# A change to a kernel

A Trainium2 kernel in raw Bass. Each change is traced through the code before it is run; then its result is given, and at the end why.

## The inputs

From the reference program:

~~~python
kernel_name = 'mk_early_fusion_d1_tok_img256_r4_9b449a'
~~~

The reference program's inputs, by name, type and shape:

~~~text
x: float32 [128, 64, 64, 1]
txt: float32 [128, 32, 64]
L0_tok_p_w: float32 [3, 32]
L0_tok_p_b: float32 [32]
L0_tok_fw1: float32 [4, 32, 32, 12, 12, 2]
L0_tok_fw2: float32 [4, 32, 32, 12, 12, 2]
L0_tok_w_w: float32 [4, 32, 32]
L0_tok_w_b: float32 [4, 32]
L0_tok_bn_g: float32 [4, 32]
L0_tok_bn_b: float32 [4, 32]
L0_tok_q_w: float32 [32, 1]
L0_tok_q_b: float32 [1]
L0_attn_E: float32 [64, 256]
L0_attn_Dx: float32 [256, 64]
L0_attn_Dy: float32 [256, 64]
L0_ffn_Wr: float32 [64, 8]
L0_ffn_W1s: float32 [64, 256]
L0_ffn_b1s: float32 [256]
L0_ffn_W2s: float32 [256, 64]
L0_ffn_b2s: float32 [64]
L0_ffn_W1p: float32 [8, 64, 256]
L0_ffn_b1p: float32 [8, 256]
L0_ffn_W2p: float32 [8, 256, 64]
L0_ffn_b2p: float32 [8, 64]
~~~

## The kernel

This version passes the check below. Parts that the changes do not touch are left out, as marked.

~~~python
from contextlib import ExitStack
import numpy as np
import concourse.bass as bass
from concourse import mybir
F32 = mybir.dt.float32
ALU = mybir.AluOpType
ACT = mybir.ActivationFunctionType
AX = mybir.AxisListType
P = 128
S = 64
C = 32
G = P // C
PX = S * S
M1 = M2 = 12
KX = 2 * M1
MODES = M1 * M2
HALF = MODES // 2
CH = 512
NCH = PX // CH
NB = 18
# ... lines 21 to 23 left out
ACC = DCZ + 2
def shape_constants():
    f = np.float64
    ang = 2 * np.pi / S
    y = np.arange(S, dtype=f)
    ky = np.arange(M2, dtype=f)
    kx = np.concatenate([np.arange(M1), np.arange(S - M1, S)]).astype(f)
    row = np.zeros((S, 32))
    row[:, 0:M2] = np.cos(ang * np.outer(y, ky))
    row[:, 16:16 + M2] = -np.sin(ang * np.outer(y, ky))
    dfty = np.stack([np.tile(row[32 * t:32 * t + 32], (4, 1)) for t in range(2)], 1)
    wt = np.where(ky == 0, 1.0, 2.0)[:, None] / S
    cy, sy = wt * np.cos(ang * np.outer(ky, y)), -wt * np.sin(ang * np.outer(ky, y))
    inv = np.zeros((32, S))
    for j in range(2):
# ... lines 39 to 45 stand in the diff
            for a2 in range(2):
                for r in range(4):
                    for b in range(4):
                        p, x = 32 * g + 16 * a2 + 4 * r + b, 16 * r + 4 * (2 * s + a2) + b
                        c, sn = np.cos(ang * x * kx), np.sin(ang * x * kx)
                        for k in range(2):
                            cols, part = slice(16 * k, 16 * k + M1), slice(M1 * k, M1 * k + M1)
# ... lines 53 to 68 stand in the diff
    ft = np.fft.fft2(planes.astype(f))[:, kx.astype(int)][..., :M2]
    ft = np.stack([ft.real, ft.imag], 0).reshape(2, 3, 2, M1, 2, 6).transpose(2, 0, 1, 4, 3, 5)
    centred = planes[0:2].astype(f) - planes[0:2].astype(f).mean(axis=(1, 2), keepdims=True)
    wtab = np.zeros((P, ACC))
    low = np.arange(P) < 64
    for n in range(NB):
        for k in range(2):
            wtab[:, Y2 + 2 * n + k] = np.where(low, 0.5, 2.0) if n < 3 else 2.0
            wtab[:, YZ + 2 * n + k] = np.where(low, 2.0, 4.0) if n < 3 else 4.0
    wtab[64:, Y2 + 2 * NB], wtab[64:, YZ + 2 * NB] = 2.0, 4.0
# ... lines 79 to 85 stand in the diff
    return {k: np.ascontiguousarray(v, dtype=np.float32) for k, v in out.items()}
def at_least(eng, sem, value):
    if isinstance(value, int) and value <= 0:
        return
    eng.wait_ge(sem, value)
def walk(eng, n, body, head=2):
# ... lines 92 to 103 left out
def each(n, body):
    for i in range(n):
        body(i, i % 4, i // 4, i == n - 1)
class Semaphores:
    def __init__(self, ctx, nc):
# ... lines 109 to 122 left out
        self.vt_ready = sem("vt_ready")
        self.fy_done = sem("fy_done")
        self.a_ready = sem("a_ready")
        self.t2_done = sem("t2_done")
        self.a2_ready = sem("a2_ready")
        self.fx_done = sem("fx_done")
        self.sp_ready = sem("sp_ready")
# ... lines 130 to 139 left out
        self.ix_done = sem("ix_done")
        self.s_ready = sem("s_ready")
        self.tt_done = sem("tt_done")
        self.t_ready = sem("t_ready")
        self.um_done = sem("um_done")
        self.uo_ready = sem("uo_ready")
# ... lines 146 to 155 left out
        self.hq_ready = sem("hq_ready")
# ... lines 157 to 164 left out
        self.sq_done = sem("sq_done")
        self.zt_done = sem("zt_done")
        self.zed_done = sem("zed_done")
        self.zq_done = sem("zq_done")
        self.yt_ready = sem("yt_ready")
# ... lines 170 to 176 left out
    def __init__(self, eng, sem, base=0):
        self.eng, self.sem, self.base, self.n = eng, sem, base, 0
    def then(self, ins):
        self.n += 1
        ins.then_inc(self.sem, 1)
        self.eng.wait_ge(self.sem, self.base + self.n)
def transform_y(nc, K, ps, vt):
    for t in range(2):
        for a in range(4):
            for g in range(G):
                rows = slice(C * a, C * a + C)
                rhs = vt[rows, g, :].rearrange("p (x t c) -> p t x c", t=2, c=C)[:, t]
                ins = nc.tensor.matmul(ps[C * g:C * g + C, a, :], K["dfty"][rows, t, :], rhs, start=(t == 0), stop=(t == 1))
    return ins
def transform_x(nc, K, ps, at):
    for s in range(2):
        for t in range(2):
            for j in range(2):
                for g in range(G):
                    rows = slice(C * g, C * g + C)
                    ins = nc.tensor.matmul(ps[64 * j:64 * j + 64, g, 0:6 * C], K["dftx"][rows, s, t, :],
# ... lines 198 to 206 stand in the diff
    return nc.vector.transpose(sp[:, g].rearrange("p x k -> p k x"), ps[:, g, 0:6 * C].rearrange("p (c k) -> p k c", k=6))
PIECES = 8
def turn_weights(eng, w_in, done, K, k):
    w, tmp, base = K["mixw"], K["mixtmp"], 3 * PIECES * k
    eng.wait_ge(w_in, 64)
    rows = slice(64 * k + C, 64 * k + 2 * C)
# ... lines 213 to 226 left out
def image_phase(nc, sems, K, images, isp, fw, grid_mid):
    s = sems
    with ExitStack() as ctx:
        px = ctx.enter_context(nc.sbuf_tensor("im_u", [P, PX], F32))
        vt = ctx.enter_context(nc.sbuf_tensor("im_vt", [P, G, 1024], F32))
        at = ctx.enter_context(nc.sbuf_tensor("im_at", [P, 2, C, 32], F32))
        sp = ctx.enter_context(nc.sbuf_tensor("im_sp", [P, G, 32, 6], F32))
        flat = ctx.enter_context(nc.sbuf_tensor("im_flat", [P, PX], F32))
        mid = ctx.enter_context(nc.sbuf_tensor("im_mid", [P, 2, PX], F32))
        junk = ctx.enter_context(nc.sbuf_tensor("im_junk", [P, 2, PX], F32))
        ps = ctx.enter_context(nc.psum_tensor("im_ps", [P, 2, 4, CH], F32))
# ... lines 238 to 240 left out
        def _(eng):
# ... lines 242 to 250 left out
            eng.wait_ge(s.sp_ready, G)
            for j in range(2):
                for k in range(2):
                    for ri in range(2):
                        rows = slice(64 * j + C * ri, 64 * j + C * ri + C)
                        eng.dma_start(isp[k, ri, j].rearrange("(g c) m -> c g m", g=G),
                                      sp[rows, :, 16 * k:16 * k + M1].rearrange("p g x k -> p g (x k)")).then_inc(s.sp_out0, 16)
            eng.wait_ge(s.sp_out0, 128)
        @block.scalar
        def _(act):
            act.wait_ge(s.in_a, 16)
            nc.scalar.activation(junk[:, 1, :], flat[:, :], ACT.Square, accum_out=gram[:, 0:1]).then_inc(s.act_step, 1)
            act.wait_ge(s.act_step, 1)
            nc.scalar.activation(junk[:, 1, :], flat[:, :], ACT.Identity, accum_out=gram[:, 3:4]).then_inc(s.act_step, 1)
        @block.vector
        def _(dve):
            dve.wait_ge(s.u_in0, 16 * 16)
            for half in range(2):
                for g in range(G):
                    turn_pixels(nc, vt, px, half, g).then_inc(s.vt_ready, 1)
            dve.wait_ge(s.fy_done, 1)
            for q in range(2):
                turn_rows(nc, at, ps[:, 0], q).then_inc(s.a2_ready, 1)
            dve.wait_ge(s.fx_done, 1)
            for g in range(G):
                turn_modes(nc, sp, ps[:, 1], g).then_inc(s.sp_ready, 1)
# ... lines 277 to 285 left out
        def _(pe):
            pe.wait_ge(s.vt_ready, 2 * G)
            pe.nop(nofuse=True)
            transform_y(nc, K, ps[:, 0], vt).then_inc(s.fy_done, 1)
# ... lines 290 to 292 left out
def mix_phase(nc, sems, tag, K, B, xsp, ysp, par, layer, first, last, grid_ft):
# ... lines 294 to 296 left out
    with ExitStack() as ctx:
# ... lines 298 to 301 left out
        junk = ctx.enter_context(nc.sbuf_tensor(f"m_j{tag}", [P, 4, CH], F32))
# ... lines 303 to 308 left out
        acc, dc = K["acc"], K["dc"]
# ... lines 310 to 312 left out
        def _(eng):
# ... lines 314 to 323 left out
            if first:
                mix_weights(eng)
                eng.wait_ge(s.s_ready, 3)
                for q in range(2):
                    for k in range(2):
                        for ri in range(2):
                            at = 64 * k + C * ri + 1
# ... lines 331 to 333 left out
            for p in range(NP):
# ... lines 335 to 337 left out
                if first:
                    for k in range(2):
                        for ri in range(2):
                            at = 64 * k + C * ri
# ... lines 342 to 369 left out
        def _(act):
# ... lines 371 to 376 left out
            for n in range(NB):
# ... lines 378 to 385 left out
                nc.scalar.activation(junk[:, 0, lo:CH], yb[:, nb, 0, lo:CH], ACT.Square,
                                     accum_out=acc[:, Y2 + 2 * n:Y2 + 2 * n + 1]).then_inc(s.sq_done, 1)
                if n == 0:
                    nc.scalar.activation(junk[64:P, 0, 0:P], yb[64:P, 0, 0, 0:P], ACT.Square,
                                         accum_out=acc[64:P, Y2 + 2 * NB:Y2 + 2 * NB + 1]).then_inc(s.st_done, 1)
                at_least(act, s.sq_done, 2 * n)
                act.wait_ge(s.ev_v, n + 1)
                nc.scalar.activation(junk[:, 1, :], yx[:, nb, 1], ACT.Square,
                                     accum_out=acc[:, Y2 + 2 * n + 1:Y2 + 2 * n + 2]).then_inc(s.sq_done, 1)
        @block.vector
        def _(dve):
# ... lines 397 to 417 left out
            for n in range(NB):
# ... lines 419 to 427 left out
                product(n, 0, slice(P if n == 0 else 0, CH), slice(0, P), YZ + 2 * n).then_inc(s.zt_done, 1)
                if n == 0:
                    product(n, 0, slice(0, P), slice(64, P), YZ + 2 * NB).then_inc(s.step, 1)
                    ve.tensor_copy(zc[:, :], zb[0:C, 0, 0, 0:P]).then_inc(s.step, 1)
                    dve.wait_ge(s.step, 2)
                    ve.tensor_tensor_reduce(dc[:, :], zc[:, :], zc[:, :], 1.0, 0.0, ALU.mult, ALU.add,
                                            acc[0:C, DCZ + first:DCZ + first + 1]).then_inc(s.step, 1)
                    dve.wait_ge(s.step, 3)
                    ve.tensor_tensor(dc[:, :], zc[:, :], yx[0:C, 0, 0, 0:P], ALU.add).then_inc(s.step, 1)
# ... lines 437 to 440 left out
                product(n, 1, slice(0, CH), slice(0, P), YZ + 2 * n + 1).then_inc(s.zt_done, 1)
                if n == 4:
                    dve.wait_ge(s.zt_done, 10)
                    dve.wait_ge(s.yo_ready, 3)
                    for x in range(1, M1):
                        at = B * ((x - 1) % 4)
                        if x > 4:
                            dve.wait_ge(s.step, x)
                        ve.tensor_tensor_reduce(junk[0:64, 3, at:at + B], yo[0:64, 0, :, x], yo[0:64, 0, :, KX - x], 1.0, 0.0,
                                                ALU.mult, ALU.add, acc[0:64, PAIR + x - 1:PAIR + x]).then_inc(s.step, 1)
        @block.tensor
        def _(pe):
            if first:
# ... lines 454 to 458 left out
                nc.tensor.matmul(zb[:, 1, 0, 0:P], K["lift_px"][:, :], K["wbd"][:, 0, :], start=True, stop=True).then_inc(s.pw_done, 1)
                nc.tensor.matmul(zb[:, 1, 1, 0:4], K["wbd"][:, 0, :], K["lift_st"][:, :], start=True, stop=True).then_inc(s.pw_done, 1)
# ... lines 461 to 467 left out
            for n in range(NB):
                k6, xq, nb = n // 3, n % 3, n % 2
                if n >= 2:
                    pe.wait_ge(s.zt_done, 2 * (n - 1))
                    pe.wait_ge(s.sq_done, 2 * (n - 1))
# ... lines 473 to 476 left out
                for x4 in range(4):
                    x = 4 * xq + x4
                    for j in range(2):
                        for r in range(2):
                            for k in range(2):
                                rows = slice(64 * k, 64 * k + 64)
                                at = 64 * j + C * r
# ... lines 484 to 486 left out
                for j in range(2):
                    for r in range(2):
                        for k in range(2):
                            rows = slice(64 * k + C * r, 64 * k + C * r + C)
                            at = 64 * j + C * r
# ... lines 492 to 494 left out
def norm_vector(nc, dve, s, K, B, n, first, scale_bias, w, t, st, ones, ps):
    ve = nc.vector
    scale, bias = scale_bias
    inv = 1.0 / (B * PX)
    c = Chain(dve, s.step)
    c.then(ve.tensor_tensor(w[:, :], K["acc"][:, :], K["wtab"][:, :], ALU.mult))
    c.then(ve.tensor_reduce(t[:, 0:1], w[:, :], AX.X, ALU.add))
    c.then(ve.bn_stats(st[:, 0:6], K["dc"][:, :]))
    c.then(ve.bn_aggr(st[:, 6:8], st[:, 0:6]))
    if first:
        gram, pst = K["gram"], K["pst"]
        c.then(ve.memset(ones[:, :], 1.0))
        c.then(ve.tensor_tensor(t[:, 1:2], gram[:, 3:4], gram[:, 3:4], ALU.mult))
# ... lines 508 to 514 stand in the diff
    width = 6 if first else 3
    c.then(ve.tensor_copy(t[:, 2:2 + width], ps[:, 0:width]))
    if first:
        c.then(ve.tensor_tensor(t[:, 9:10], pst[:, 0:1], t[:, 5:6], ALU.mult))
        for q in range(2):
            c.then(ve.tensor_tensor(t[:, 10:11], pst[:, 1 + q:2 + q], t[:, 6 + q:7 + q], ALU.mult))
            c.then(ve.scalar_tensor_tensor(out=t[:, 9:10], in0=t[:, 10:11], scalar=2.0, in1=t[:, 9:10],
                                           op0=ALU.mult, op1=ALU.add))
        c.then(ve.tensor_tensor(t[:, 9:10], t[:, 9:10], pst[:, 0:1], ALU.mult))
        c.then(ve.tensor_tensor(t[:, 2:3], t[:, 2:3], t[:, 9:10], ALU.add))
# ... lines 525 to 536 left out
    c.then(ve.scalar_tensor_tensor(out=t[:, 13:14], in0=t[:, 3:4], scalar=1.0 / PX, in1=K["w_b"][:, 0:1],
                                   op0=ALU.mult, op1=ALU.add))
    c.then(ve.tensor_tensor(t[:, 13:14], K["w_b"][:, 0:1], t[:, 13:14], ALU.subtract))
    c.then(ve.tensor_tensor(t[:, 13:14], t[:, 13:14], scale, ALU.mult))
    c.then(ve.tensor_tensor(bias, K["bn_b"][:, 0:1], t[:, 13:14], ALU.add))
    dve.sem_inc(s.aggr, 1)
def norm_tensor(nc, pe, s, K, first, t, st, ones, ps):
# ... lines 544 to 547 left out
    nc.tensor.matmul(ps[:, 1:3], K["groupsum"][0:C, :], st[:, 6:8], start=True, stop=True).then_inc(s.pe_step, 1)
def inverse_x(nc, K, ps, yt, q):
    for t in range(2):
# ... lines 551 to 559 stand in the diff
                               ps[:, 2 * q:2 * q + 2, :].rearrange("p j (c m) -> p c j m", m=16))
def turn_spectrum(nc, yt, ysb):
    return nc.vector.transpose(yt[:, :, :].rearrange("p g (c k) -> p k g c", k=6), ysb)
def field_phase(nc, sems, tag, K, V, ysp, xsp, n, images, fw, layer, scale_bias, rows):
    s = sems
    first, last_layer = images is not None, rows is not None
    scale, bias = scale_bias
    with ExitStack() as ctx:
        v = ctx.enter_context(nc.sbuf_tensor(f"p_v{tag}", [P, 4, PX], F32))
        ysb = ctx.enter_context(nc.sbuf_tensor(f"p_y{tag}", [P, 2, 6, G, 32], F32))
        yt = ctx.enter_context(nc.sbuf_tensor(f"p_yt{tag}", [P, G, 6 * C], F32))
        st = ctx.enter_context(nc.sbuf_tensor(f"p_t{tag}", [P, 2, 32, C], F32))
        ps = ctx.enter_context(nc.psum_tensor(f"p_ps{tag}", [P, 2, 4, CH], F32))
        if last_layer:
            h_img, q_w, q_b = rows
            hb = ctx.enter_context(nc.sbuf_tensor("p_h", [P, 2, 2, CH], F32))
            qbd = ctx.enter_context(nc.sbuf_tensor("p_q", [P, G], F32))
            qb = ctx.enter_context(nc.sbuf_tensor("p_qb", [P, 1], F32))
        else:
# ... lines 579 to 585 stand in the diff
        n_1 = ctx.enter_context(nc.sbuf_tensor(f"n_1{tag}", [P, P], F32))
        far = 0 if last_layer else 1
        u_in, y_in = [s.u_in0, s.u_in1, s.u_in2, s.u_in3], [s.y_in0, s.y_in1]
        u_out, sp_out = [s.u_out0, s.u_out1, s.u_out2, s.u_out3], [s.sp_out0, s.sp_out1]
        hq_out = [s.hq_out0, s.hq_out1]
        loads = 8 if first else 1
        block = ctx.enter_context(nc.Block())
# ... lines 593 to 599 stand in the diff
                                  v[rows, b].rearrange("p (g m) -> p g m", g=G)).then_inc(u_out[b], 16)
            def spectrum(i, e):
                eng.wait_ge(s.sp_ready, G * i + G)
                for j in range(2):
                    for k in range(2):
                        eng.dma_start(xsp[64 * k:64 * k + 64, j, bass.ds(G * i, G)],
                                      sp[64 * j:64 * j + 64, e, :, 16 * k:16 * k + M1].rearrange("p g x k -> p g (x k)"))\
                            .then_inc(sp_out[e], 16)
            def rows_out(i, e):
                eng.wait_ge(s.hq_ready, 2 * i + 2)
                for g in range(G):
# ... lines 611 to 622 stand in the diff
                        eng.dma_start(v[C * g:C * g + 1, b].rearrange("o (a r m) -> o a r m", a=4, r=4), img[g:g + 1])\
                            .then_inc(u_in[b], 16)
                        eng.dma_start(v[C * g + 1:C * g + 4, b], K["grid_px"]).then_inc(u_in[b], 16)
                else:
                    eng.dma_start(v[:, b], V[i]).then_inc(u_in[b], 16)
                if not last_layer and isinstance(i, int) and i < 4:
                    load_weights(eng, s, K, fw, layer + 1, i)
                if last_layer:
                    if not (isinstance(i, int) and i < 3):
                        rows_out(i - 3, (b + 1) % 2)
# ... lines 633 to 640 stand in the diff
                    eng.dma_start(qbd[C * a:C * a + C, a:a + 1], q_w).then_inc(s.const_in, 16)
                eng.dma_start(qb[:, 0:1], q_b.rearrange("(a o) -> a o", o=1).broadcast_to([P, 1])).then_inc(s.const_in, 16)
            each(n, body)
            if last_layer:
                for i in range(n - 3, n):
                    rows_out(i, i % 2)
                eng.wait_ge(s.hq_out0, 32 * n)
                eng.wait_ge(s.hq_out1, 32 * n)
# ... lines 649 to 655 stand in the diff
                for e in range(2):
                    eng.wait_ge(sp_out[e], 32 * n)
        @block.gpsimd
        def _(pool):
            if not last_layer:
                for k in range(2):
# ... lines 662 to 680 stand in the diff
                    act.wait_ge(hq_out[e], 64 * r)
# ... lines 682 to 778 stand in the diff
                    for g in range(G):
# ... lines 780 to 825 stand in the diff
                        at = 1024 * g + CH * half
# ... lines 827 to 858 stand in the diff
    layers = d["w_w"].shape[0]
    def sb(name, shape):
        return ctx.enter_context(nc.sbuf_tensor("k_" + name, shape, F32))
    K = {
        "mixw": sb("mixw", [P, C * MODES, 2]), "mixtmp": sb("mixtmp", [P, C * MODES // PIECES]),
# ... lines 864 to 870 stand in the diff
        K[name] = sb(name, list(d[name].shape))
    K["grid_px"] = d["grid_px"]
    sb_t = sb("scale_bias", [P, 2])
# ... lines 874 to 922 left out
    ve = nc.vector
# ... lines 924 to 928 left out
    chain.then(ve.scalar_tensor_tensor(out=w[:, 1], in0=w[:, 1], scalar=0.25, in1=w[:, 1], op0=ALU.mult, op1=ALU.mult))
# ... lines 930 to 933 left out
def token_norm_phase(nc, sems, W, h_img, txt, d, le_dram):
    s = sems
    h = W["e"]
    T, B, D = h.shape
    halves = (slice(0, B // 2), slice(B // 2, B))
    with ExitStack() as ctx:
# ... lines 940 to 943 left out
        ps = ctx.enter_context(nc.psum_tensor("t_ps", [P, 6, P], F32))
        block = ctx.enter_context(nc.Block())
        @block.sync
        def _(eng):
            for half, done in zip(halves, (s.in_a, s.in_b)):
                eng.dma_start(h[0:S, half], h_img.rearrange("n g (t d) -> t (n g) d", d=D)[:, half]).then_inc(done, 16)
                eng.dma_start(h[S:T, half], txt.rearrange("b t d -> t b d")[:, half]).then_inc(done, 16)
# ... lines 951 to 964 left out
                    nc.tensor.transpose(ps[0:D, 2 * j + q, :], raw[:, j, q, :], W["eye"][:, :])
            for q in range(2):
                ins = nc.tensor.transpose(ps[:, 4 + q, 0:D], rawe[:, q, :], W["eye"][0:D, 0:D])
# ... lines 968 to 1014 left out
def update_phase(nc, sems, W, usum):
    s = sems
    T, B, D = W["e"].shape
    n, CT = B // 4, 4 * T
    with ExitStack() as ctx:
        et = ctx.enter_context(nc.sbuf_tensor("up_et", [D, 2, CT], F32))
        eb = ctx.enter_context(nc.sbuf_tensor("up_eb", [T, 2, 4, D], F32))
        row = ctx.enter_context(nc.sbuf_tensor("up_row", [1, B * T], F32))
# ... lines 1023 to 1040 left out
                    ins = nc.tensor.transpose(pt[par][:, T * b:T * b + T], eb[:, par, b, :], W["eye"][0:T, 0:T])
# ... lines 1042 to 1086 left out
def decay_phase(nc, sems, usum, coef):
    s = sems
    B, T = usum.shape
# ... lines 1090 to 1129 left out
def attention_phase(nc, sems, W, h_img, txt, coef, le_dram, e2t_dram):
    s = sems
    T, B, D = W["e"].shape
    NB = 8
# ... lines 1134 to 1136 left out
    with ExitStack() as ctx:
        def sb(name, shape):
            return ctx.enter_context(nc.sbuf_tensor("at_" + name, shape, F32))
# ... lines 1140 to 1150 left out
        st = sb("st", [T, 3 * NB, 6])
# ... lines 1152 to 1238 left out
        def _(dve):
# ... lines 1240 to 1265 left out
            def outputs(k, par, q):
                for hh in range(2):
                    cols = slice(HT * hh, HT * hh + HT)
# ... lines 1269 to 1314 left out
                        ins = nc.tensor.transpose(ps_t[q][0:D, T * b:T * b + T], src[:, 4 * q + b, :], W["eye"][0:T, 0:T])
# ... lines 1316 to 1381 left out
def gate_phase(nc, sems, W, d, gates):
    s = sems
    T, B, D = W["e"].shape
    E = 8
    with ExitStack() as ctx:
        def sb(name, shape):
            return ctx.enter_context(nc.sbuf_tensor("g_" + name, shape, F32))
# ... lines 1389 to 1479 left out
def expert_phase(nc, sems, W, d, out, e2t_dram, gates):
    s = sems
    T, B, D = W["e"].shape
    E, NB = 8, 4
# ... lines 1484 to 1486 left out
    with ExitStack() as ctx:
        def sb(name, shape, dt=F32):
            return ctx.enter_context(nc.sbuf_tensor("x_" + name, shape, dt))
# ... lines 1490 to 1499 left out
        ps_e = [ctx.enter_context(nc.psum_tensor(f"x_pe{b}", [P, CH], F32)) for b in range(2)]
# ... lines 1501 to 1550 left out
        def _(dve):
# ... lines 1552 to 1562 left out
            def body(i, par, r, last):
                dve.wait_ge(m_in[par], 16 * r + 16)
                later = not (isinstance(i, int) and i == 0)
# ... lines 1566 to 1578 left out
        def _(pe):
# ... lines 1580 to 1589 left out
            def outputs(i, par, e):
# ... lines 1591 to 1595 left out
                for half in range(2):
                    ins = nc.tensor.matmul(ps_e[par][D * half:D * half + D, 0:CT], w2[:, e, half, :],
                                           ht[:, (2 * e + half) % 6, :], start=(e == 0), stop=(e == E),
                                           skip_group_check=True)
# ... lines 1600 to 1625 left out
def tokens(nc, ctx, sems, d, h_img, out):
    B, L, D = d["txt"].shape
    T = S + L
    def sb(name, shape, c=ctx):
        return c.enter_context(nc.sbuf_tensor("w_" + name, shape, F32))
# ... lines 1631 to 1641 left out
            eng.dma_start(W["eye"][:, :], d["eye"]).then_inc(sems.const_in, 16)
# ... lines 1643 to 1660 left out
def program(nc, d, out):
    B = d["x"].shape[0]
# ... lines 1663 to 1671 left out
def kernel(**inputs):
# ... lines 1673 to 1677 left out
    B, L, D = inputs["txt"].shape
# ... lines 1679 to 1688 left out
~~~

## The check

Each version is built for the chip and then run in the instruction-level simulator with its race detector on. The run must end, and the outputs must be finite and agree with the reference within bounds. A version can fail by a data race, a semaphore race, a deadlock, NaN or inf, wrong values, a read of memory that it has not written, or a refusal by the build. The simulator fills memory that was never written with NaN and refuses most reads of bytes that still belong to an earlier tile. The race detector takes semaphore waits and drains, with what follows from them, as order. Queue order serves between TensorE's matmuls and transposes, except in the row-tile case below; on another engine it does not order a compute instruction's write after an earlier compute instruction's read, whatever the distance. It also counts as data races, when nothing orders them, two engines on one PSUM bank and 32-partition quadrant, reads included; two matmuls from different row tiles of one tiling mode into one bank and quadrant; and two Pool instructions in which different Q7 cores both read or both write the same 16 partitions, the cores being counted from each operand's start partition. A wait on an engine's compute instruction covers its earlier compute instructions. Most reads of SBUF or PSUM bytes last written under another tensor's name are refused, padding included.

## Change 1, to the kernel above

~~~diff
--- before.py
+++ after.py
@@ -39,7 +39,7 @@
         inv[16 * j:16 * j + 6] = cy[6 * j:6 * j + 6]
         inv[16 * j + 8:16 * j + 14] = sy[6 * j:6 * j + 6]
     inv[8] = 0.0
-    idfty = np.kron(np.eye(4), inv)
+    idfty = np.tile(np.kron(np.eye(2), inv), (2, 1))
     dftx = np.zeros((P, 2, 2, 64))
     for g in range(G):
         for s in range(2):
@@ -53,16 +53,15 @@
                             im = slice(32 + 16 * k, 32 + 16 * k + M1)
                             dftx[p, s, 0, cols], dftx[p, s, 1, cols] = c[part], sn[part]
                             dftx[p, s, 0, im], dftx[p, s, 1, im] = -sn[part], c[part]
-    idftx = np.zeros((2, 2, 32, 2, 2, P))
-    for h in range(2):
-        for r in range(4):
-            for a in range(4):
-                for b in range(4):
-                    p, x = 32 * b + 16 * h + 4 * r + a, 16 * r + 4 * a + b
-                    c, sn = np.cos(ang * x * kx) / S, np.sin(ang * x * kx) / S
-                    for j in range(2):
-                        idftx[j, 0, 0:KX, 0, h, p], idftx[j, 0, 0:KX, 1, h, p] = c, sn
-                        idftx[j, 1, 0:KX, 0, h, p], idftx[j, 1, 0:KX, 1, h, p] = -sn, c
+    idftx = np.zeros((2, 2, 32, 2, 64))
+    for r in range(4):
+        for a in range(4):
+            for b in range(4):
+                p, x = 32 * (b % 2) + 16 * (b // 2) + 4 * r + a, 16 * r + 4 * a + b
+                c, sn = np.cos(ang * x * kx) / S, np.sin(ang * x * kx) / S
+                for j in range(2):
+                    idftx[j, 0, 0:KX, 0, p], idftx[j, 0, 0:KX, 1, p] = c, sn
+                    idftx[j, 1, 0:KX, 0, p], idftx[j, 1, 0:KX, 1, p] = -sn, c
     lin = np.linspace(0.0, 1.0, S, dtype=np.float32)
     planes = np.stack([np.broadcast_to(lin[:, None], (S, S)), np.broadcast_to(lin[None], (S, S)), np.ones((S, S))])
     px = planes.reshape(3, 4, 4, 4, S).transpose(0, 2, 1, 3, 4).reshape(3, PX)
@@ -79,7 +78,7 @@
     wtab[0:32, PAIR:PAIR + 11], wtab[32:64, PAIR:PAIR + 11] = 1.0, -1.0
     wtab[0:32, DCZ] = -1.0
     out = {
-        "dfty": dfty, "dftx": dftx, "idftx": idftx.reshape(P, 2, 2, P), "idfty": idfty, "eye": np.eye(P),
+        "dfty": dfty, "dftx": dftx, "idftx": idftx.reshape(P, 2, 64), "idfty": idfty, "eye": np.eye(P),
         "groupsum": np.tile(np.eye(C), (4, 4)), "wtab": wtab / PX, "grid_px": px, "grid_ft": ft.reshape(2, 2, 3, 2, HALF),
         "grid_mid": centred.reshape(2, PX), "grid_sq": np.full((P, 1), (centred[0] ** 2).sum()),
     }
@@ -198,9 +197,9 @@
                                            at[rows, s, :, 16 * t + 6 * j:16 * t + 6 * j + 6],
                                            start=(s == 0 and t == 0), stop=(s == 1 and t == 1))
     return ins
-def turn_pixels(nc, vt, px, half, g):
-    at = 1024 * g + CH * half
-    return nc.vector.transpose(vt[:, g, CH * half:CH * half + CH], px[:, at:at + CH])
+def turn_pixels(nc, vt, px, half, g, count=1):
+    cols = slice(CH * half, CH * half + CH)
+    return nc.vector.transpose(vt[:, g:g + count, cols], px[:, 1024 * g:1024 * (g + count)].rearrange("p (g m) -> p g m", g=count)[:, :, cols])
 def turn_rows(nc, at, ps, s):
     return nc.vector.transpose(at[:, s], ps[:, 2 * s:2 * s + 2].rearrange("p a (x c) -> p c a x", c=C))
 def turn_modes(nc, sp, ps, g):
@@ -508,7 +507,7 @@
         c.then(ve.scalar_tensor_tensor(out=gram[:, 0:1], in0=t[:, 1:2], scalar=-1.0 / PX, in1=gram[:, 0:1],
                                        op0=ALU.mult, op1=ALU.add))
     else:
-        c.then(ve.tensor_reduce(t[:, 1:2], K["zs"][:, 0:NCH * n], AX.X, ALU.add))
+        c.then(ve.tensor_reduce(t[:, 1:2], K["zs"][:, 0:4 * n], AX.X, ALU.add))
         c.then(ve.tensor_tensor(t[:, 0:1], t[:, 0:1], t[:, 1:2], ALU.add))
     dve.sem_inc(s.aggr, 1)
     dve.wait_ge(s.pe_step, 1)
@@ -551,9 +550,19 @@
         for h in range(2):
             for j in range(2):
                 rows = slice(64 * j, 64 * j + 64)
-                out = ps[:, 2 * q + j, :].rearrange("p (c t k) -> p t c k", t=2, k=8)[:, t, :, 0:6]
-                ins = nc.tensor.matmul(out, K["idftx"][rows, t, h, :], yt[rows, 2 * q + h, :], start=(h == 0), stop=(h == 1),
+                out = ps[64 * h:64 * h + 64, 2 * q + j, :].rearrange("p (c t k) -> p t c k", t=2, k=8)[:, t, :, 0:6]
+                ins = nc.tensor.matmul(out, K["idftx"][rows, t, :], yt[rows, 2 * q + h, :], start=True, stop=True,
                                        skip_group_check=True)
+    return ins
+def inverse_y(nc, K, ps, st, half, q):
+    for d in range(2):
+        for b in range(2):
+            at, cols = 16 * b + 4 * (2 * half + d), 256 * d + P * b
+            for h in range(2):
+                rows = slice(64 * h, 64 * h + 64)
+                lines = st[rows, q, at:at + 4, :].rearrange("p a c -> p (a c)")
+                ins = nc.tensor.matmul(ps[:, 2 * q + h, cols:cols + P], lines, K["idfty"][rows, :],
+                                       start=False, stop=True, skip_group_check=True)
     return ins
 def turn_inverse(nc, st, ps, q):
     return nc.vector.transpose(st[:, q].rearrange("p x c -> p c x"),
@@ -579,7 +588,7 @@
             vt = ctx.enter_context(nc.sbuf_tensor(f"p_vt{tag}", [P, G, 1024], F32))
             at = ctx.enter_context(nc.sbuf_tensor(f"p_at{tag}", [P, 2, C, 32], F32))
             sp = ctx.enter_context(nc.sbuf_tensor(f"p_sp{tag}", [P, 2, G, 32, 6], F32))
-            junk = ctx.enter_context(nc.sbuf_tensor(f"p_j{tag}", [P, 2, CH], F32))
+            junk = ctx.enter_context(nc.sbuf_tensor(f"p_j{tag}", [P, 2, 2, CH], F32))
         n_w = ctx.enter_context(nc.sbuf_tensor(f"n_w{tag}", [P, ACC], F32))
         n_t = ctx.enter_context(nc.sbuf_tensor(f"n_t{tag}", [P, 16], F32))
         n_s = ctx.enter_context(nc.sbuf_tensor(f"n_s{tag}", [C, 8], F32))
@@ -593,7 +602,7 @@
         @block.sync
         def _(eng):
             def store(i, b):
-                eng.wait_ge(s.uo_ready, NCH * i + NCH)
+                eng.wait_ge(s.uo_ready, 4 * i + 4)
                 for a in range(4):
                     rows = slice(C * a, C * a + C)
                     eng.dma_start(V[i].rearrange("(g c) (a m) -> a c g m", g=G, a=4)[a],
@@ -611,12 +620,13 @@
                     eng.dma_start(h_img[i, g].rearrange("(r a m) -> a r m", r=4, a=4),
                                   hb[32 * g:32 * g + 4, e].rearrange("p t (r m) -> p (t r) m", r=2)).then_inc(hq_out[e], 16)
             def body(i, b, r, last):
-                at_least(eng, s.ix_done, 2 * (i - 1))
+                at_least(eng, s.yt_ready, i - 1)
                 eng.dma_start(ysb[:, b % 2].rearrange("p k g x -> p k (g x)"), ysp[:, :, bass.ds(G * i, G)].rearrange("k p g x -> p k (g x)")).then_inc(y_in[b % 2], 16)
                 if last_layer:
                     at_least(eng, s.hq_done, i - 3)
                 else:
                     at_least(eng, u_out[b], 64 * r)
+                    at_least(eng, s.zq_done, 2 * (i - 3))
                 if first:
                     img = images.rearrange("(n g) (r a b) y -> n g a r (b y)", g=G, r=4, a=4)[i]
                     for g in range(G):
@@ -633,8 +643,8 @@
                 else:
                     if not (isinstance(i, int) and i < 3):
                         store(i - 3, (b + 1) % 4)
-                    if not (isinstance(i, int) and i < 4):
-                        spectrum(i - 4, b % 2)
+                    if i >= 5:
+                        spectrum(i - 5, (i - 5) % 2)
             if last_layer:
                 eng.wait_ge(s.st_done, 1)
                 for a in range(4):
@@ -649,7 +659,8 @@
             else:
                 for i in range(n - 3, n):
                     store(i, i % 4)
-                for i in range(n - 4, n):
+                    spectrum(i - 2, i % 2)
+                for i in range(n - 2, n):
                     spectrum(i, i % 2)
                 for b in range(4):
                     eng.wait_ge(u_out[b], 16 * n)
@@ -662,19 +673,20 @@
                     turn_weights(pool, s.w_in, s.w_fix, K, k)
         @block.scalar
         def _(act):
-            def evict(i, b, half):
-                for g in range(G):
-                    at = 1024 * g + CH * half
-                    act.wait_ge(s.um_done, NCH * i + G * half + g + 1)
-                    nc.scalar.activation(v[:, b, at:at + CH], ps[:, half if last_layer else b % 2, g, :],
+            def evict(i, half):
+                image = v[:, i % 4].rearrange("p (g m) -> p g m", g=G)
+                for q in range(2):
+                    act.wait_ge(s.um_done, 4 * i + 2 * half + q + 1)
+                    nc.scalar.activation(image[:, 2 * q:2 * q + 2, CH * half:CH * half + CH],
+                                         ps[:, half if last_layer else i % 2, 2 * q:2 * q + 2, :],
                                          ACT.Identity if last_layer else ACT.Relu, bias=bias, scale=scale).then_inc(s.uo_ready, 1)
-            def squares(i, e, half):
+            def squares(i, half):
                 act.wait_ge(s.zq_done, 2 * i + half + 1)
-                for a in range(4):
-                    at = NCH * i + 4 * half + a
+                for q in range(2):
+                    at = 4 * i + 2 * half + q
                     at_least(act, s.sq_done, at - 1)
-                    nc.scalar.activation(junk[:, a % 2, :], ps[:, e, a, :], ACT.Square,
-                                         accum_out=K["zs"][:, bass.ds(at, 1)]).then_inc(s.sq_done, 1)
+                    nc.scalar.activation(junk[:, q, :, :], ps[:, (i + 1 - half) % 2, 2 * q:2 * q + 2, :], ACT.Square,
+                                         accum_out=K["zs"][:, at:at + 1]).then_inc(s.sq_done, 1)
             def rows_in(i, e, r):
                 act.wait_ge(s.hq_done, i + 1)
                 if not (isinstance(i, int) and i < 2):
@@ -682,97 +694,97 @@
                 for half in range(2):
                     nc.scalar.activation(hb[:, e, half, :], ps[:, 1, half, :], ACT.Identity, bias=qb[:, 0:1]).then_inc(s.hq_ready, 1)
             def body(i, b, r, last):
-                later = not (isinstance(i, int) and i == 0)
-                if last_layer:
-                    evict(i, b, 0)
-                    evict(i, b, 1)
-                    rows_in(i, b % 2, 2 * r + b // 2)
-                else:
-                    evict(i, b, 0)
-                    if later:
-                        squares(i - 1, 1 - b % 2, 0)
-                    evict(i, b, 1)
-                    if later:
-                        squares(i - 1, 1 - b % 2, 1)
-                    if last:
-                        squares(i, 1, 0)
-                        squares(i, 1, 1)
+                if i < n:
+                    evict(i, 0)
+                if not last_layer and 1 <= i <= n:
+                    squares(i - 1, 0)
+                if i < n:
+                    evict(i, 1)
+                if not last_layer and 1 <= i <= n:
+                    squares(i - 1, 1)
+                if last_layer and i < n:
+                    rows_in(i, i % 2, i // 2)
             act.wait_ge(s.aggr, 2)
             nc.scalar.activation(n_t[:, 11:12], n_t[:, 8:9], ACT.Sqrt).then_inc(s.act_step, 1)
             act.wait_ge(s.aggr, 3)
             if last_layer:
                 act.wait_ge(s.const_in, 80)
-            each(n, body)
+            each(n + 1, body)
         @block.vector
         def _(dve):
             ve = nc.vector
-            def spectrum_turn(i, e, r):
-                dve.wait_ge(y_in[e], 16 * r + 16)
+            def spectrum_turn(i):
+                dve.wait_ge(y_in[i % 2], 16 * (i // 2) + 16)
                 at_least(dve, s.ix_done, 2 * i)
-                turn_spectrum(nc, yt, ysb[:, e]).then_inc(s.yt_ready, 1)
-            def inverse_turn(i, e, q):
+                turn_spectrum(nc, yt, ysb[:, i % 2]).then_inc(s.yt_ready, 1)
+            def inverse_turn(i, q):
                 dve.wait_ge(s.ix_done, 2 * i + q + 1)
-                at_least(dve, s.um_done, NCH * i)
-                turn_inverse(nc, st, ps[:, e], q).then_inc(s.t_ready, 1)
-            def rows_turn(i, e, q):
+                if i >= 1:
+                    dve.wait_ge(s.um_done, 4 * i - 1 + q)
+                turn_inverse(nc, st, ps[:, 0 if last_layer else (i + 1) % 2], q).then_inc(s.t_ready, 1)
+            def pixels_turn(i, half, q):
+                dve.wait_ge(s.uo_ready, 4 * i + 2 * half + q + 1)
+                at_least(dve, s.fy_done, i)
+                turn_pixels(nc, vt, v[:, i % 4], half, 2 * q, 2).then_inc(s.vt_ready, 1)
+            def rows_turn(i):
                 dve.wait_ge(s.fy_done, i + 1)
                 at_least(dve, s.fx_done, i)
-                turn_rows(nc, at, ps[:, e], q).then_inc(s.a2_ready, 1)
-            def pixels_turn(i, b, half):
+                for q in range(2):
+                    turn_rows(nc, at, ps[:, i % 2], q).then_inc(s.a2_ready, 1)
+            def modes_turn(i):
+                dve.wait_ge(s.fx_done, i + 1)
+                at_least(dve, sp_out[i % 2], 64 * (i // 2))
                 for g in range(G):
-                    dve.wait_ge(s.uo_ready, NCH * i + G * half + g + 1)
-                    at_least(dve, s.fy_done, i)
-                    turn_pixels(nc, vt, v[:, b], half, g).then_inc(s.vt_ready, 1)
-            def modes_turn(i, e, r, ps_e):
-                dve.wait_ge(s.fx_done, i + 1)
-                at_least(dve, sp_out[e], 64 * r)
-                for g in range(G):
-                    turn_modes(nc, sp[:, e], ps[:, ps_e], g).then_inc(s.sp_ready, 1)
+                    turn_modes(nc, sp[:, i % 2], ps[:, (i + 1) % 2], g).then_inc(s.sp_ready, 1)
             def body(i, b, r, last):
-                e, r2 = b % 2, 2 * r + b // 2
-                later = not (isinstance(i, int) and i == 0)
-                if not last_layer:
-                    if later:
-                        rows_turn(i - 1, 1 - e, 0)
-                        rows_turn(i - 1, 1 - e, 1)
-                    pixels_turn(i, b, 0)
-                if not last:
-                    spectrum_turn(i + 1, 1 - e, r2 if e == 0 else r2 + 1)
-                if not last_layer:
-                    pixels_turn(i, b, 1)
-                if not last:
-                    inverse_turn(i + 1, 0 if last_layer else e, 0)
-                    inverse_turn(i + 1, 0 if last_layer else e, 1)
-                if not last_layer:
-                    if later:
-                        modes_turn(i - 1, 1 - e, r2 if e == 1 else r2 - 1, 1 - e)
-                    if last:
-                        rows_turn(i, e, 0)
-                        rows_turn(i, e, 1)
-                        modes_turn(i, e, r2, 1 - (e + 1) % 2)
+                if last_layer:
+                    if i + 1 < n:
+                        spectrum_turn(i + 1)
+                        inverse_turn(i + 1, 0)
+                        inverse_turn(i + 1, 1)
+                    return
+                if 1 <= i <= n:
+                    pixels_turn(i - 1, 1, 0)
+                    pixels_turn(i - 1, 1, 1)
+                if i >= 2:
+                    modes_turn(i - 2)
+                if i + 1 < n:
+                    spectrum_turn(i + 1)
+                if i < n:
+                    pixels_turn(i, 0, 0)
+                if 1 <= i <= n:
+                    rows_turn(i - 1)
+                if i < n:
+                    pixels_turn(i, 0, 1)
+                if i + 1 < n:
+                    inverse_turn(i + 1, 0)
+                    inverse_turn(i + 1, 1)
             for b in range(4):
                 ve.memset(ps[:, far, b, :], 0.0).then_inc(s.s_ready, 1)
             if last_layer:
                 ve.memset(qbd[:, :], 0.0).then_inc(s.st_done, 1)
             norm_vector(nc, dve, s, K, G * n, n, first, scale_bias, n_w, n_t, n_s, n_1, ps[:, 1 - far, 0])
-            spectrum_turn(0, 0, 0)
-            inverse_turn(0, 0 if last_layer else 1, 0)
-            inverse_turn(0, 0 if last_layer else 1, 1)
-            each(n, body)
+            spectrum_turn(0)
+            inverse_turn(0, 0)
+            inverse_turn(0, 1)
+            each(n + 2, body)
         @block.tensor
         def _(pe):
-            def pixels(i, b, r, half):
-                e = half if last_layer else b % 2
+            def pixels(i, half):
+                e, b = half if last_layer else i % 2, i % 4
                 if half == 0:
-                    pe.wait_ge(u_in[b], 16 * loads * (r + 1))
-                    if last_layer:
+                    pe.wait_ge(u_in[b], 16 * loads * (i // 4 + 1))
+                if last_layer:
+                    if half == 0:
                         pe.wait_ge(s.t_ready, 2 * i + 2)
                     else:
-                        at_least(pe, s.sp_ready, G * (i - 1))
-                elif last_layer:
-                    at_least(pe, s.hq_ready, 2 * i)
+                        at_least(pe, s.hq_ready, 2 * i)
+                elif half == 0:
+                    at_least(pe, s.sq_done, 4 * (i - 1))
+                elif i == 0:
+                    pe.wait_ge(s.uo_ready, 2)
                 else:
-                    pe.wait_ge(s.uo_ready, NCH * i + G)
+                    pe.wait_ge(s.sq_done, 4 * (i - 1) + 2)
                 pe.nop(nofuse=True)
                 depth, weights = (4, K["pwbd"][:, :]) if first else (C, K["wbd"][:, 0, :])
                 for a in range(4):
@@ -780,46 +792,46 @@
                         rows, at = slice(C * g, C * g + depth), 1024 * a + CH * half
                         nc.tensor.matmul(ps[C * a:C * a + C, e, g, :], weights[rows, C * g:C * g + C], v[rows, b, at:at + CH],
                                          start=True, stop=False, skip_group_check=True)
-                for g in range(G):
-                    if g % 2 == 0:
-                        pe.wait_ge(s.t_ready, 2 * i + g // 2 + 1)
-                    for d in range(2):
-                        at = 16 * (g % 2) + 4 * (2 * half + d)
-                        lines = st[:, g // 2, at:at + 4, :].rearrange("p a c -> p (a c)")
-                        ins = nc.tensor.matmul(ps[:, e, g, 256 * d:256 * d + 256], lines, K["idfty"][:, :],
-                                               start=False, stop=True, skip_group_check=True)
-                    ins.then_inc(s.um_done, 1)
-            def channels(i, b, e, half):
-                if half == 0:
+                for q in range(2):
+                    if half == 0:
+                        pe.wait_ge(s.t_ready, 2 * i + q + 1)
+                        pe.nop(nofuse=True)
+                    inverse_y(nc, K, ps[:, e], st, half, q).then_inc(s.um_done, 1)
+            def channels(i, half):
+                if half == 1:
                     pe.wait_ge(s.a2_ready, 2 * i + 2)
+                elif i == n - 1:
+                    pe.wait_ge(s.sq_done, 4 * i)
                 else:
-                    pe.wait_ge(s.sq_done, NCH * i + 4)
+                    pe.wait_ge(s.uo_ready, 4 * (i + 1) + 2)
                 pe.nop(nofuse=True)
                 for g in range(G):
                     for a in range(4):
                         rows, at = slice(C * a, C * a + C), 1024 * g + CH * half
-                        ins = nc.tensor.matmul(ps[C * g:C * g + C, e, a, :], K["wbd"][rows, 1, rows], v[rows, b, at:at + CH],
-                                               start=True, stop=True)
+                        ins = nc.tensor.matmul(ps[C * g:C * g + C, (i + 1 - half) % 2, a, :], K["wbd"][rows, 1, rows],
+                                               v[rows, i % 4, at:at + CH], start=True, stop=True)
                 ins.then_inc(s.zq_done, 1)
-            def spectrum(i, e):
+            def spectrum(i):
                 pe.wait_ge(s.yt_ready, i + 1)
-                at_least(pe, s.uo_ready, NCH * i - (G if last_layer else 0))
+                at_least(pe, s.uo_ready, 4 * i - (2 if last_layer else 0))
                 pe.nop(nofuse=True)
                 for q in range(2):
-                    inverse_x(nc, K, ps[:, e], yt, q).then_inc(s.ix_done, 1)
-            def x_product(i, e):
+                    inverse_x(nc, K, ps[:, 0 if last_layer else (i + 1) % 2], yt, q).then_inc(s.ix_done, 1)
+            def x_product(i):
                 pe.wait_ge(s.a2_ready, 2 * i + 2)
-                pe.wait_ge(s.sq_done, NCH * i + NCH)
+                if i == n - 2:
+                    pe.wait_ge(s.uo_ready, 4 * n)
+                elif i == n - 1:
+                    pe.wait_ge(s.sq_done, 4 * i + 2)
                 pe.nop(nofuse=True)
-                transform_x(nc, K, ps[:, e], at).then_inc(s.fx_done, 1)
-            def y_product(i, e, last):
-                pe.wait_ge(s.vt_ready, NCH * i + NCH)
-                if not last:
-                    pe.wait_ge(s.t_ready, 2 * i + 4)
+                transform_x(nc, K, ps[:, (i + 1) % 2], at).then_inc(s.fx_done, 1)
+            def y_product(i):
+                pe.wait_ge(s.vt_ready, 4 * i + 4)
+                at_least(pe, s.sp_ready, G * i)
                 pe.nop(nofuse=True)
-                transform_y(nc, K, ps[:, e], vt).then_inc(s.fy_done, 1)
+                transform_y(nc, K, ps[:, i % 2], vt).then_inc(s.fy_done, 1)
             def project(i, b):
-                pe.wait_ge(s.uo_ready, NCH * i + NCH)
+                pe.wait_ge(s.uo_ready, 4 * i + 4)
                 pe.nop(nofuse=True)
                 for half in range(2):
                     for g in range(G):
@@ -827,32 +839,32 @@
                         ins = nc.tensor.matmul(ps[32 * g:32 * g + G, 1, half, :], qbd[:, :], v[:, b, at:at + CH], start=True, stop=True)
                 ins.then_inc(s.hq_done, 1)
             def body(i, b, r, last):
-                e = b % 2
-                later = not (isinstance(i, int) and i == 0)
-                pixels(i, b, r, 0)
-                if not last_layer and later:
-                    channels(i - 1, (b + 3) % 4, 1 - e, 0)
-                pixels(i, b, r, 1)
-                if not last_layer and later:
-                    channels(i - 1, (b + 3) % 4, 1 - e, 1)
-                if not last:
-                    spectrum(i + 1, 0 if last_layer else e)
                 if last_layer:
+                    pixels(i, 0)
+                    pixels(i, 1)
+                    if i + 1 < n:
+                        spectrum(i + 1)
                     project(i, b)
-                else:
-                    if later:
-                        x_product(i - 1, 1 - e)
-                    y_product(i, e, last)
-                    if last:
-                        channels(i, b, 1, 0)
-                        channels(i, b, 1, 1)
-                        x_product(i, 1)
+                    return
+                if i < n:
+                    pixels(i, 0)
+                if i >= 2:
+                    x_product(i - 2)
+                if 1 <= i <= n:
+                    channels(i - 1, 0)
+                    y_product(i - 1)
+                if i < n:
+                    pixels(i, 1)
+                if 1 <= i <= n:
+                    channels(i - 1, 1)
+                if i + 1 < n:
+                    spectrum(i + 1)
             if last_layer:
                 pe.wait_ge(s.const_in, 80)
             norm_tensor(nc, pe, s, K, first, n_t, n_s, n_1, ps[:, 1 - far, 0])
             pe.wait_ge(s.s_ready, 4)
-            spectrum(0, 0 if last_layer else 1)
-            each(n, body)
+            spectrum(0)
+            each(n if last_layer else n + 2, body)
 def operator(nc, ctx, sems, d, h_img):
     B = d["x"].shape[0]
     n = B // G
@@ -864,7 +876,7 @@
         "wbd": sb("wbd", [P, 2, P]), "pwbd": sb("pwbd", [P, P]), "lift_mix": sb("lift_mix", [P, P]), "pst": sb("pst", [P, 4]),
         "lift_px": sb("lift_px", [P, P]), "lift_st": sb("lift_st", [P, 4]), "gram": sb("gram", [P, 4]),
         "w_b": sb("w_b", [P, 1]), "bn_g": sb("bn_g", [P, 1]), "bn_b": sb("bn_b", [P, 1]),
-        "acc": sb("acc", [P, ACC]), "dc": sb("dc", [C, P]), "zs": sb("zs", [P, NCH * n]),
+        "acc": sb("acc", [P, ACC]), "dc": sb("dc", [C, P]), "zs": sb("zs", [P, 4 * n]),
     }
     names = ("dfty", "dftx", "idftx", "idfty", "groupsum", "wtab", "grid_sq")
     for name in names:
~~~

### Trace

1. The hunks in order.
- `idfty` becomes `np.tile(np.kron(np.eye(2), inv), (2, 1))`, 128x128 instead of 128x256.
- `idftx` becomes [P, 2, 64], and its column index p is regrouped.
- `turn_pixels` gains `count`. The `zs` reduce covers 4n columns.
- `inverse_x` writes 64-partition outputs with `start=True`. `inverse_y` is new, with K=64.
- `junk` grows to [P, 2, 2, CH].
- Sync: `uo_ready` counts by 4, the `ysb` guard moves to `yt_ready`, `zq_done` now guards `v`, and `spectrum` lags by 5.
- ACT: two-bank evictions and squares. DVE: new order, n+2 trips. PE: new order, new PSUM halves and waits. `zs` becomes 4n wide.

2. Tables. `inverse_x` writes partition 64h + 32(b%2) + 16(b//2) + 4r + a. `turn_inverse` transposes 32x32 blocks, so `st` has partition 32(2h + b%2) + 16j + m and x slot 16(b//2) + 4r + a. `inverse_y` takes `at = 16*b + 4*(2*half+d)` and rows 64h. `kron(eye(2), inv)` sends block b%2 to columns 64(b%2)+y, and `cols = 256*d + P*b` adds the rest, giving 256d + 64(2(b//2) + b%2) + y in bank 2q+h = g. If x = 16r+4a+b is the pixel index, b must be 2(b//2)+b%2, and it is. The layout is the old one.

3. Shapes. In `inverse_x` lhsT is [64, 64] and rhs is [64, 192], with out [64, 32, 6]. In `inverse_y` lhsT is [64, 128] and rhs is [64, 128], with out [128, 128] inside one bank. All contractions match.

4. PSUM bits. Does the second `start=True` (t=1) destroy t=0? The Trainium skill's page on PSUM says that it clears bits and not data, and nothing accumulates there. `inverse_y` adds with `start=False`. The pixel matmuls had started each bank in all four quadrants over 512 columns, so it accumulates. Columns 6 and 7 are unwritten: they hold the zero memset at first, old finite pixels later, and meet zero rows of `inv`.

5. Row tiles. `inverse_x` sends row tile j to bank 2q+j. `inverse_y` sends row tile h to bank 2q+h. Pixel matmuls send row tile g to bank g; channel and y matmuls send tile a to bank a. Within each mode a bank has one row tile. One junction remains: the pixel matmul for g=1 uses rows 32-63 in a 32-row mode, then `inverse_y` h=1 uses rows 64-127 in a 64-row mode, both on bank 1, with queue order alone. The conflict is stated for different row tiles of one tiling mode, and these are two modes. This stays a residual risk.

6. PSUM halves. In PE body i, let e=i%2 and o=1-e. The writes are pixels(i,0) e, x(i-2) o, channels(i-1,0) e, y(i-1) o, pixels(i,1) e, channels(i-1,1) o, spectrum(i+1) e.
- pixels(i,0): the last data in e was channels(i-2,1), read by squares. `sq_done, 4*(i-1)` covers it.
- x(i-2): o held spectrum(i). `t_ready` 2i+2 was waited in pixels(i,0).
- channels(i-1,0): `uo_ready, 4*(i+1)+2` with argument i-1 gives 4i+2, which is evict(i,0).
- y(i-1): `sp_ready, G*i` with argument i-1 covers modes_turn(i-2).
- pixels(i,1): `sq_done` 4(i-1)+2 is squares(i-1,0).
- channels(i-1,1): `a2_ready` 2i covers rows_turn(i-1).
- spectrum(i+1): `uo_ready` 4(i+1) covers evict(i,1).
All readers use the matching half: squares `(i + 1 - half) % 2`, inverse_turn and modes_turn `(i+1)%2`, evict and rows_turn `i % 2`.

7. First trip. Norm uses half 0 bank 0. Can pixels(0,0) overwrite it before DVE copies it? `spectrum(0)` waits `yt_ready` 1, and that turn follows `norm_vector` on DVE, so this closes. pixels(0,1) waits `uo_ready` 2. y(0) targets half 0, which held spectrum(1), and pixels(1,0) waited `t_ready` 4.

8. Last trips. Body n: x(n-2) goes to half (n-1)%2, last used by pixels(n-1,1), and it waits `uo_ready` 4n. channels(n-1,0) goes to half n%2, last used by channels(n-2,1), and it waits `sq_done` 4(n-1). Body n+1: x(n-1) goes to half n%2 after channels(n-1,0), and it waits `sq_done` 4(n-1)+2. Each special case names the right reader.

9. SBUF reuse. `inverse_turn(i,q)` overwrites `st[:, q]`. Its last reader is inverse_y(i-1,1,q), whose `um_done` count is 4(i-1)+3+q = 4i-1+q, exactly the wait. `vt` waits `fy_done` i, `at` waits `fx_done` i, and `yt` waits `ix_done` 2i. `ysb` slot i%2 was read by spectrum_turn(i-2), and `yt_ready` i-1 is that count. `junk[:, q]` was last written two squares earlier, and `sq_done` at-1 covers it. `v` slot i%4: `u_out` 64r covers the store. `zq_done` 2(i-3) covers channels(i-4), which through `a2_ready`, `fy_done` and `vt_ready` covers the pixel turns.

10. ACT to PE on two banks. `um_done` for q=0 frees banks 0 and 1 while PE writes banks 2 and 3. The Trainium skill's page on TensorE says that matmuls complete in program order, so the last matmul of `inverse_y` covers the bank of h=0. Evict(i,0) writes half-0 columns only after every pixel matmul of that half.

11. Deadlock. DVE body i: pixels_turn(i-1,1,*) needs evict(i-1,1). modes(i-2) needs x(i-2), which precedes y(i-1) on PE. spectrum_turn(i+1) needs spectrum(i). pixels_turn(i,0,*) needs y(i-1), whose `vt_ready` 4i came from the first two turns. rows(i-1) then frees channels(i-1,1), which frees spectrum(i+1), then inverse_turn(i+1). ACT: evict(i,0), squares(i-1,0), evict(i,1), squares(i-1,1) follow the same order. No cycle.
Sync body i needs `uo_ready` 4(i-2), so PE body i-3, whose y(i-4) needs modes(i-5). That one waits for the `sp` slot sent by spectrum(i-7), issued in sync body i-2. It is acyclic. The tail sends n-5, n-4, n-3, then n-2, n-1. store(n-1) needs modes(n-3), whose slot was freed by spectrum(n-5), already issued.

12. Last layer. pixels(i,0) waits `t_ready` 2i+2, pixels(i,1) waits `hq_ready` 2i, spectrum(i+1) waits 4(i+1)-2 = evict(i,0), and project waits 4i+4. rows_in uses i//2, equal to the old 2r+b//2. The extra ACT and DVE trips do nothing.

13. Space and forms. `junk` adds 4096 bytes, the tables return 2048 and `zs` returns 16n, so growth is about 2 KiB. The printed phase buffers total about 123 KB and the printed constants roughly 46 KB, far from 208 KiB. `image_phase` calls `turn_pixels` with count 1, a [P,1,512] operand on both sides. ACT reads [P,2,512] of PSUM into the same shape, within its PSUM limit. `zs` gets 4n partial sums, all written before the next norm reads 4n.

14. Weighing. No value, count or ordering fault was found. The riskiest new access is `inverse_y` accumulating into banks just started by pixel matmuls on other rows; the differing tiling modes and one row tile per bank in each mode close it under the stated rule. The forecast is a pass, with doubt kept on that junction.

Verdict before the run: it passes the check (chance of passing: 73 in 100).

### Result

The version passed the check. It also gave the right result on a Trainium2 chip.

## Why change 1 passed

A near version deadlocked:

~~~text
DeadlockException: Deadlock detected!
simulate(): machine quiescent with 11 timeline(s) still parked — deadlock:
  Core 0: ACT waits for PE, PE waits for ACT.
  The program has branches, so an instruction said to be still to come may never run.
  Core 0: ACT is stuck at I-3179 (Activation, kernel.py:679): um_done (Sem133) is 126 and must be >= 127. PE I-10395 (Matmult, kernel.py:564) would add 1, but comes 57 instructions after I-10337, where PE is stuck; 271 more instructions would add to it.
[cut]
~~~

From that version to this one:

~~~diff
--- before.py
+++ after.py
@@ -660,5 +660,6 @@
                 for i in range(n - 3, n):
                     store(i, i % 4)
-                for i in range(n - 5, n):
+                    spectrum(i - 2, i % 2)
+                for i in range(n - 2, n):
                     spectrum(i, i % 2)
                 for b in range(4):
~~~

The weakest place is the end of the sync queue. By the printed code, `modes_turn(i)` reuses `sp` slot i%2 only after `at_least(dve, sp_out[i % 2], 64 * (i // 2))`. PE's `y_product(i)` needs `at_least(pe, s.sp_ready, G * i)`, and `pixels(i+1, 1)` follows it.

The near version issued all tail stores before `for i in range(n - 5, n)`. Its ACT waits for `um_done` 127 = 4·31+2+0+1, the first half-1 eviction of image 31, so n is at least 32; a stop in the tail makes it 32. PE likely stands at the nop of `y_product(30)`: 32 y matmuls, a nop, 16 pixel and 8 inverse matmuls follow it, 57 in all. That product needs `sp_ready` 120, so `modes_turn(29)`, which needs `sp_out[1]` 896: fourteen odd spectra, the last being 27. The body sends only up to 26. Spectrum 27 stood behind `store(31)`, which needs `uo_ready` 128 and so the parked ACT. The message names only ACT and PE; the DVE and sync links come from the code.

Here `spectrum(i - 2, i % 2)` inside the store loop issues 27 after `store(29)` and 28 after `store(30)`, both before `store(31)`. The rule is from the code: a queue issues in order, so a send must not stand behind a wait that depends on it.

The trace in hindsight. Step 11 decided it: "store(n-1) needs modes(n-3), whose slot was freed by spectrum(n-5), already issued" is exactly the near version's cycle; with n = 32 it is `store(31)`, `modes_turn(29)` and spectrum 27. One statement is too narrow: step 5 gives the junction on bank 1 alone, but banks 2 and 3 have it too: on bank 2 the pixel matmul for g=2 uses rows 64-95 and `inverse_y` with q=1, h=0 then uses rows 0-63, and on bank 3 the pixel matmul for g=3 uses rows 96-127 and `inverse_y` with q=1, h=1 then uses rows 64-127. The pass settles for the checker the doubt of steps 5 and 14, the change from 32-row pixel matmuls to 64-row `inverse_y` matmuls in one bank; the separate chip run gave the right result too. Step 13 rests partly on left-out lines: its space totals cover only printed buffers.

To carry over. When a software-pipelined loop is lagged further, write out the drain on each issuing queue with real indices, and check that every send which frees a slot stands before the first wait that needs the slot's next user.
